# A change to a kernel

A Trainium2 kernel in Tile for eight cores. Each change is traced through the code before it is run; then its result is given, and at the end why.

## The inputs

From the reference program:

~~~python
kernel_name = 'mk_xattn_ffn_d2_seqx_r4_99bfd0'
~~~

The reference program's inputs, by name, type and shape, before any split over the cores:

~~~text
x: bfloat16 [8, 256, 256]
ctx_1024: bfloat16 [8, 256, 256]
L0_xattn_in_proj_w: bfloat16 [768, 256]
L0_xattn_in_proj_b: bfloat16 [768]
L0_xattn_out_w: bfloat16 [256, 256]
L0_xattn_out_b: bfloat16 [256]
L0_ffn_router_w: bfloat16 [16, 256]
L0_ffn_gate_up_w: bfloat16 [16, 256, 512]
L0_ffn_down_w: bfloat16 [16, 256, 256]
L0_ffn_shared_gate_w: bfloat16 [512, 256]
L0_ffn_shared_up_w: bfloat16 [512, 256]
L0_ffn_shared_down_w: bfloat16 [256, 512]
L1_xattn_Wq: bfloat16 [256, 256]
L1_xattn_bq: bfloat16 [256]
L1_xattn_Wk: bfloat16 [256, 256]
L1_xattn_bk: bfloat16 [256]
L1_xattn_Wv: bfloat16 [256, 256]
L1_xattn_bv: bfloat16 [256]
L1_xattn_Wo: bfloat16 [256, 256]
L1_xattn_bo: bfloat16 [256]
L1_ffn_W_router: bfloat16 [256, 8]
L1_ffn_b_router: bfloat16 [8]
L1_ffn_W1: bfloat16 [8, 256, 1024]
L1_ffn_b1: bfloat16 [8, 1024]
L1_ffn_W2: bfloat16 [8, 1024, 256]
L1_ffn_b2: bfloat16 [8, 256]
~~~

## The kernel

This version passes the check below. Parts that the changes do not touch are left out, as marked.

~~~python
import ml_dtypes
import numpy as np
import concourse.bass as bass
from concourse import mybir
BF = mybir.dt.bfloat16
F32 = mybir.dt.float32
F16 = mybir.dt.float16
I32 = mybir.dt.int32
A = mybir.AluOpType
ACT = mybir.ActivationFunctionType
AX = mybir.AxisListType
PS = bass.MemoryType.PSUM
ZLO, ZHI = 2.0**-60, 2.0**60
C0 = 64
# ... lines 15 to 17 left out
def fast_path(tc, nc, ins, wp, ap, tp, psM, cst, msk, zz, flg, acc1, cst_d, msk_d, io_d):
    PE, V, S, G = nc.tensor, nc.vector, nc.scalar, nc.gpsimd
    ident, tri, ones = cst[:, 0:128], cst[:, 128:256], cst[:, 256:384]
    def load(name, shape, src, eng=None, dt=BF, t=None):
        t = t if t is not None else wp.tile(shape, dt, name=name)
        (eng or nc.sync).dma_start(out=t[:], in_=src)
        return t
    def rows(n):
        return ins[n][:, :].rearrange("(b p) d -> p b d", p=128)
# ... lines 27 to 32 left out
    xb16 = load("xb16", [128, 2, 256], ins["x"][:, :, :].rearrange(tok, p=128))
    cx16 = load("cx16", [128, 2, 256], ins["ctx_1024"][:, :, :].rearrange(tok, p=128), S)
    load("cst", None, cst_d[:, :], S, t=cst)
    S.activation(out=warm[:], in_=neghalf[:], func=ACT.Exp)
    ipw = load("ipw", [128, 6, 256], rows("L0_xattn_in_proj_w"))
    br0 = load("br0", [6, 128], ins["L0_xattn_in_proj_b"][:].rearrange("(b p) -> b p", p=128))
    load("msk", None, msk_d[:, :], t=msk)
    ow0 = load("ow0", [128, 2, 256], rows("L0_xattn_out_w"))
    ob0 = load("ob0", [128, 256], ins["L0_xattn_out_b"][:].partition_broadcast(128))
    rw0 = load("rw0", [16, 256], ins["L0_ffn_router_w"][:, :])
    sg = load("sg", [128, 4, 256], rows("L0_ffn_shared_gate_w"))
    su = load("su", [128, 4, 256], rows("L0_ffn_shared_up_w"))
# ... lines 45 to 54 stand in the diff
        gu.append(load(f"gu{q}", [128, 4, 2, 512], ins["L0_ffn_gate_up_w"][4 * q : 4 * q + 4].rearrange("e (k p) f -> p e k f", p=128)))
    for q in range(4):
        dw.append(load(f"dw{q}", [128, 4, 2, 256], ins["L0_ffn_down_w"][4 * q : 4 * q + 4].rearrange("e (k p) f -> p e k f", p=128)))
    rw1 = load("rw1", [128, 2, 8], rows("L1_ffn_W_router"))
    rb1 = load("rb1", [1, 8], ins["L1_ffn_b_router"][:].unsqueeze(0))
    b2r = load("b2r", [8, 256], ins["L1_ffn_b2"][:, :])
    w1, w2 = [], []
    for e in range(8):
        wc = wp.tile([128, 4096], BF, name=f"wc{e}", tag=f"gu{e - 4}" if e > 4 else f"wc{e}")
        w1.append(wc[:, 0:2048].rearrange("p (k f) -> p k f", k=2))
        w2.append(wc[:, 2048:4096].rearrange("p (k f) -> p k f", k=8))
        nc.sync.dma_start(out=w1[e], in_=ins["L1_ffn_W1"][e].rearrange("(k p) f -> p k f", p=128))
        nc.sync.dma_start(out=w2[e], in_=ins["L1_ffn_W2"][e].rearrange("(k p) f -> p k f", p=128))
    def cp(eng, o, i):
        if eng is S:
            S.copy(out=o, in_=i)
        else:
            eng.tensor_copy(out=o, in_=i)
    def psum(shape, dt=F32):
        return psM.tile(shape, dt, name="mm", tag="mm")
    def tok_tile(nm, dt=BF, tag=None):
        return ap.tile([128, 2, 256], dt, name=nm, tag=tag or nm)
    def tgroup(dst, blocks, eng):
        pt = psum([128, len(blocks) * 128], BF)
        for i, b in enumerate(blocks):
            PE.transpose(pt[:, i * 128 : (i + 1) * 128], b, ident)
        cp(eng, dst, pt[:])
    def sqT(nm, w, eng):
        t = tok_tile(nm)
        tgroup(t[:], [w[:, b, k * 128 : (k + 1) * 128] for k in range(2) for b in range(2)], eng)
        return t
    def ln_a(xin, tb, nm):
        st = ap.tile([128, 6], F32, name=f"st{nm}{tb}")
        mv = ap.tile([128, 2], F32, name=f"mv{nm}{tb}")
        V.bn_stats(out=st[:], in_=xin[:, tb, :])
        V.bn_aggr(out=mv[:], in_=st[:])
        V.tensor_scalar(out=mv[:, 1:2], in0=mv[:, 1:2], scalar1=1e-5, scalar2=None, op0=A.add)
        G.tensor_tensor(out=mv[:, 1:2], in0=mv[:, 1:2], in1=neghalf[:], op=A.pow)
        return mv
    def ln_b(xin, xn, tb, mv):
        V.tensor_scalar(out=xn[:, tb, :], in0=xin[:, tb, :], scalar1=mv[:, 0:1], scalar2=mv[:, 1:2], op0=A.subtract, op1=A.mult)
    def trans_tok(xn, xT, tb, eng):
        pt = psum([128, 2, 128], BF)
        for k in range(2):
            PE.transpose(pt[:, k, :], xn[:, tb, k * 128 : (k + 1) * 128], ident)
        cp(eng, xT[:, :, tb * 128 : (tb + 1) * 128], pt[:])
    def cols(t, base=0):
        return lambda k, ob: t[:, k, base + ob * 128 : base + ob * 128 + 128]
    def bias_k(bcols, nm):
        bm = ap.tile([128, 2, 2], F32, name="bm" + nm)
        G.tensor_tensor(out=bm[:], in0=msk[:, 0:2].unsqueeze(2).to_broadcast([128, 2, 2]), in1=bcols.unsqueeze(1).to_broadcast([128, 2, 2]), op=A.mult)
        return bm
    def k_mm(wk):
        pks = []
        for ob in range(2):
            pk = psum([128, 256])
            for k in range(2):
                PE.matmul(pk[:], lhsT=wk(k, ob), rhs=cT[:, k, :], start=(k == 0), stop=(k == 1))
            pks.append(pk)
        return pks
    def k_ev(pk, kk, ob, bm, bcols, eng):
        for p in range(2):
            if eng is S:
                S.activation(out=kk[p][:, ob, :], in_=pk[:], func=ACT.Identity, scale=msk[:, p : p + 1], bias=bm[:, p, ob : ob + 1])
            else:
                V.tensor_scalar(out=kk[p][:, ob, :], in0=pk[:], scalar1=bcols[:, ob : ob + 1], scalar2=msk[:, p : p + 1], op0=A.add, op1=A.mult)
    def v_proj(wv, vv, eng):
        pv = psum([128, 2, 256])
        for tb in range(2):
# ... lines 124 to 130 left out
    def out_const(woT, bcols, obc, nm):
        bvb = ap.tile([128, 2, 128], BF, name="bvb" + nm)
        G.tensor_copy(out=bvb[:], in_=bcols.unsqueeze(2).to_broadcast([128, 2, 128]))
        pc = psum([128, 256])
        for k in range(2):
            PE.matmul(pc[:], lhsT=bvb[:, k, :], rhs=woT[:, k, :], start=(k == 0), stop=(k == 1))
        cb = ap.tile([128, 256], F32, name="cb" + nm)
        V.tensor_tensor(out=cb[:], in0=pc[:], in1=obc[:], op=A.add)
        return cb
    def attn_out(po, on, tb, zi):
        rz = zz[:, zi * 16 : zi * 16 + 16]
        V.reciprocal(out=rz, in_=po[:, :, 16])
        V.tensor_tensor(out=on[:, tb, :].rearrange("p (h d) -> p h d", d=16), in0=po[:, :, 0:16], in1=rz.unsqueeze(2).to_broadcast([128, 16, 16]), op=A.mult)
    def proj(oT, woT, xres, xo, tb):
        py = psum([128, 256])
        for k in range(2):
            PE.matmul(py[:], lhsT=oT[:, k, tb * 128 : (tb + 1) * 128], rhs=woT[:, k, :], start=(k == 0), stop=(k == 1))
        V.tensor_tensor(out=xo[:, tb, :], in0=py[:], in1=xres[:, tb, :], op=A.add)
    ph = psum([128, 512])
    for i in range(7):
        PE.matmul(ph[:], lhsT=hot[:, 0:128], rhs=hot[:], start=True, stop=True)
    vv0, vv1 = v_tile("0"), v_tile("1")
    cT, xn0, xT0 = tok_tile("cT"), tok_tile("xn0"), tok_tile("xT0")
    mvs = [ln_a(xb16, tb, "0") for tb in range(2)]
    ln_b(xb16, xn0, 0, mvs[0])
    for tb in range(2):
        trans_tok(cx16, cT, tb, S)
# ... lines 158 to 165 stand in the diff
    bT0 = ap.tile([128, 6], F32, name="bT0")
    cp(V, bT0[:], pb[:])
    bm0 = bias_k(bT0[:, 2:4], "0")
    for tb in range(2):
        trans_tok(xn0, xT0, tb, (V, S)[tb])
    kk0 = [tok_tile(f"kk0{p}") for p in range(2)]
    pk = k_mm(cols(ipT, 256))
    k_ev(pk[0], kk0, 0, bm0, bT0[:, 2:4], V)
    k_ev(pk[1], kk0, 1, bm0, bT0[:, 2:4], S)
    Q0 = tok_tile("Q0")
    pq = []
    for ob in range(2):
        t = psum([128, 256])
        for k in range(2):
            PE.matmul(t[:], lhsT=cols(ipT)(k, ob), rhs=xT0[:, k, :], start=(k == 0), stop=(k == 1))
        pq.append(t)
    S.activation(out=Q0[:, 0, :], in_=pq[0][:], func=ACT.Identity, bias=bT0[:, 0:1])
    V.tensor_scalar(out=Q0[:, 1, :], in0=pq[1][:], scalar1=bT0[:, 1:2], scalar2=None, op0=A.add)
    def s_mm(sp, t, kk, Q, ob, p, c, ks, qs):
        for j in (2 * t, 2 * t + 1):
            rs = slice(32 * j, 32 * j + 32)
            PE.matmul(sp[t][:, j % 2, c : c + 128], lhsT=kk[p][rs, ob, ks], rhs=Q[rs, ob, qs], start=True, stop=True)
    def half(w):
        return slice(w * 128, w * 128 + 128)
    on0, oT0, xn1, xT1 = tok_tile("on0"), tok_tile("oT0"), tok_tile("xn1"), tok_tile("xT1")
    x1, xr0 = tok_tile("x1", F32), tok_tile("xr0", F32)
    with tc.tile_pool(name="psS", bufs=2, space=PS) as psS:
        def s_tiles():
            return [psS.tile([128, 2, 512], F32, name="S", tag="S") for _ in range(2)]
        def exp(sp):
            e = tp.tile([128, 2, 512], BF, name="P")
            S.activation(out=e[:], in_=sp[:], func=ACT.Exp)
            return e
        def S0(sp, w, ts):
            for ob in range(2):
                for p in range(2):
                    for t in ts:
                        s_mm(sp, t, kk0, Q0, ob, p, (ob * 2 + p) * 128, half(w), half(w))
        def PV0(po, e, w, t):
            for j in (2 * t, 2 * t + 1):
                for ob in range(2):
                    for p in range(2):
                        c = (ob * 2 + p) * 128
                        h = ob * 8 + j * 2 + p
                        PE.matmul(po[:, h, :], lhsT=e[:, j % 2, c : c + 128], rhs=vv0[:, w, h, :], start=True, stop=True)
        spa = s_tiles()
        S0(spa, 0, (0, 1))
        ea = [exp(spa[0]), exp(spa[1])]
        for k in range(2):
            ipT_group(k, 4, 6, V)
# ... lines 216 to 257 stand in the diff
        def route_top(r, xT, rT, tb, bias):
            E = r.E
            pl = psum([128, E])
            if bias is not None:
                PE.matmul(pl[:], lhsT=ones[0:1, :], rhs=bias, start=True, stop=False)
            for k in range(2):
                PE.matmul(pl[:], lhsT=xT[:, k, half(tb)], rhs=rT[:, k, :], start=(k == 0 and bias is None), stop=(k == 1))
            return pl
        def route_init(E, nm):
            r = R()
# ... lines 268 to 276 left out
        def route_pick(r, pls, tbs, counts):
            E = r.E
            for tb in tbs:
                cp(V, r.lg[:, tb, :], pls[tb][:])
            for tb in tbs:
                V.max(out=r.mx[:, tb, :], in_=r.lg[:, tb, :])
            for tb in tbs:
                V.max_index(out=r.ix[:, tb, :], in_max=r.mx[:, tb, :], in_values=r.lg[:, tb, :])
            it = msk[:, 2 : 2 + E].unsqueeze(1).to_broadcast([128, 2, E])
            for tb in tbs:
                V.tensor_tensor(out=r.oh[:, tb], in0=it, in1=r.ix[:, tb, 0:2].unsqueeze(2).to_broadcast([128, 2, E]), op=A.is_equal)
            if counts:
                for tb in tbs:
                    V.tensor_tensor(out=r.gt[:, tb], in0=it, in1=r.ix[:, tb, 0:2].unsqueeze(2).to_broadcast([128, 2, E]), op=A.is_gt)
            for tb in tbs:
                V.tensor_tensor(out=r.mk[:, tb, :], in0=r.oh[:, tb, 0, :], in1=r.oh[:, tb, 1, :], op=A.add)
            if counts:
                for tb in tbs:
                    V.tensor_tensor(out=r.gm[:, tb, :], in0=r.gt[:, tb, 0, :], in1=r.gt[:, tb, 1, :], op=A.add)
        def route_pos(r, counts):
            pp = psum([128, 4, r.E])
            mks = [r.mk[:, t, :] for t in range(2)]
            gms = [r.gm[:, t, :] for t in range(2)] if counts else []
            seq = [[(tri, mks[0])], [(tri, mks[1]), (ones, mks[0])], [(ones, m) for m in mks], [(ones, m) for m in gms]]
            for i in range(2):
                seq[i] += [(ones, m) for m in gms]
            for i in range(4 if counts else 3):
                for n, (l, m) in enumerate(seq[i]):
                    PE.matmul(pp[:, i, :], lhsT=l, rhs=m, start=(n == 0), stop=(n == len(seq[i]) - 1))
            return pp
# ... lines 307 to 315 stand in the diff
        ioc = iota[:, 512:1536].rearrange("p (c e) -> p c e", e=16)
        Pe = [ap.tile([128, C0, 16], BF, name=f"Pe0{t}", tag=f"Pe0{t}") for t in range(2)]
        for tb in range(2):
            V.tensor_tensor(out=Pe[tb][:], in0=ioc, in1=pm0[:, tb, :].unsqueeze(1).to_broadcast([128, C0, 16]), op=A.is_equal)
        V.tensor_scalar(out=zz[:, 64:80], in0=pp0[:, 2, :], scalar1=-1.0, scalar2=C0 + 0.5, op0=A.mult, op1=A.add)
        g0 = ap.tile([128, 2, 16], F32, name="g0")
        g0b = ap.tile([128, 2, 16], BF, name="g0b")
        S.activation(out=g0[:], in_=r0.lg[:], func=ACT.Tanh, scale=0.5)
        G.tensor_scalar(out=g0b[:], in0=g0[:], scalar1=1.0, scalar2=0.5, op0=A.add, op1=A.mult)
        hs = ap.tile([128, 4, 256], BF, name="hs")
        sh = []
        def shared_mm(sb):
            ps = psum([128, 2, 256])
            for g, wT in enumerate((sgT, suT)):
                for k in range(2):
                    PE.matmul(ps[:, g, :], lhsT=wT[:, k, half(sb)], rhs=xT1[:, k, :], start=(k == 0), stop=(k == 1))
            th = tp.tile([128, 256], BF, name="ths")
            S.activation(out=th[:], in_=ps[:, 0, :], func=ACT.Silu)
            sh.append((th, ps))
# ... lines 335 to 357 stand in the diff
        def gate_up(q):
            ps = psS.tile([128, 4, 4, C0], F32, name="S", tag="S")
            for i in range(4):
                e = q * 4 + i
                for fb in range(4):
                    for k in range(2):
                        PE.matmul(ps[:, i, fb, :], lhsT=gu[q][:, i, k, fb * 128 : fb * 128 + 128], rhs=xg[:, k, e, :], start=(k == 0), stop=(k == 1))
            th = tp.tile([128, 4, 2, C0], BF, name="th")
            S.activation(out=th[:], in_=ps[:, :, 0:2, :], func=ACT.Silu)
            V.tensor_tensor(out=hT0[:, q * 4 : q * 4 + 4], in0=th[:], in1=ps[:, :, 2:4, :], op=A.mult)
        def down(g2, eng):
            py = psum([128, 2, 256])
            for g in range(2):
                for fb in range(2):
                    for i in range(2):
                        e = (g2 * 2 + g) * 2 + i
                        PE.matmul(py[64 * i : 64 * i + 64, g, :], lhsT=hT0[:, e, fb, :], rhs=dw[e // 4][:, e % 4, fb, :], start=(fb == 0), stop=(fb == 1))
            cp(eng, ys0[:, g2 * 2 : g2 * 2 + 2, :], py[:])
        pT0 = ap.tile([128, 8, 256], BF, name="pT0", tag="pT0")
        def pw_T(h, eng):
            pp = psum([128, 4, 256], BF)
            for g in range(4):
                for tb in range(2):
                    gg = h * 4 + g
                    for i in range(2):
                        PE.transpose(pp[64 * i : 64 * i + 64, g, half(tb)], Pw[tb][:, :, 2 * gg + i], ident)
            cp(eng, pT0[:, h * 4 : h * 4 + 4, :], pp[:])
        gate_up(0)
        V.tensor_tensor(out=Pw[0][:], in0=Pe[0][:], in1=g0b[:, 0, :].unsqueeze(1).to_broadcast([128, C0, 16]), op=A.mult)
        gate_up(1)
        V.tensor_tensor(out=Pw[1][:], in0=Pe[1][:], in1=g0b[:, 1, :].unsqueeze(1).to_broadcast([128, C0, 16]), op=A.mult)
# ... lines 389 to 442 stand in the diff
        def S1(sp, r, t):
            qb, ob = rounds[r]
            for p in range(2):
                for kb in range(2):
                    s_mm(sp, t, kk1, Q1, ob, p, (p * 2 + kb) * 128, half(kb), half(qb))
        def PV1(po, e, r, t):
            qb, ob = rounds[r]
            for j in (2 * t, 2 * t + 1):
                for p in range(2):
                    h = ob * 8 + j * 2 + p
                    for kb in range(2):
                        PE.matmul(po[:, h, :], lhsT=e[:, j % 2, (p * 2 + kb) * 128 : (p * 2 + kb) * 128 + 128], rhs=vv1[:, kb, h, :], start=(kb == 0), stop=(kb == 1))
        pos = [psum([128, 16, 17]) for _ in range(2)]
        sp = s_tiles()
# ... lines 457 to 463 stand in the diff
        for r in range(4):
            po = pos[rounds[r][0]]
            nsp, nes = None, []
            if r < 3:
                nsp = s_tiles()
            for t in range(2):
                if r < 3:
# ... lines 471 to 505 stand in the diff
    shp, base = {}, {}
    Pk = [ap.tile([128, 2, 512], BF, name=f"Pk{t}", tag=("Pe00", "Pe01")[t]) for t in range(2)]
    Pu = [ap.tile([128, 512], BF, name=f"Pu{t}", tag=("xn0", "xT0")[t]) for t in range(2)]
    for tb in range(2):
        for k in range(2):
            V.tensor_scalar(out=Pk[tb][:, k, :], in0=iota[:, 0:512], scalar1=sl[:, tb, k : k + 1], scalar2=None, op0=A.is_equal)
        V.tensor_tensor(out=Pu[tb][:], in0=Pk[tb][:, 0, :], in1=Pk[tb][:, 1, :], op=A.add)
    xgp = ap.tile([128, 2, 768], BF, name="xgp", tag="ipT")
    G.memset(xgp[:, :, 512:768], 0.0)
    pxs = [psE.tile([128, 512], F32, name="E", tag="E") for _ in range(2)]
    for tb in range(2):
        for db in range(2):
            PE.matmul(pxs[db][:], lhsT=xn3[:, tb, db * 128 : (db + 1) * 128], rhs=Pu[tb][:], start=(tb == 0), stop=(tb == 1))
    pys = [psum([128, 2, 256]) for _ in range(2)]
    for t in pys:
        S.activation(out=t[:].rearrange("p a b -> p (a b)"), in_=iota[:, 0:512], func=ACT.Copy)
    for en, eng in zip(ETS, (PE, S, V)):
        _, vals = nc.values_load_multi_w_load_instructions(nb[0:1, :], engines=[en], min_val=0, max_val=512, skip_runtime_bounds_check_because=WHY)
        base[en] = vals[8:16]
        shp[en] = [eng.shape_register(e) for e in range(8)]
        for e in range(0, 8, 4):
            eng.move_shape(shp[en][e : e + 4], [[(1, vals[i])] for i in range(e, e + 4)])
    tP, tS, tV = [shp[en] for en in ETS]
    bS, bV = base[ETS[1]], base[ETS[2]]
    cp(S, xgp[:, 0, 0:512], pxs[0][:])
    cp(V, xgp[:, 1, 0:512], pxs[1][:])
    yt1 = wp.tile([128, 2, 768], BF, name="yt1", tag="ipw")
    xge, hTs = [None] * 8, [None] * 8
    def grab(e):
        xge[e] = ap.tile([128, 2, 256], BF, name=f"xge{e}", tag=("Pw00", "Pw01", "on0", "oT0")[e % 4])
        V.tensor_copy(out=xge[e][:], in_=xgp[:, :, bass.ds(bV[e], 256)])
    def stage1(e):
        hT = hTs[e] = ap.tile([128, 8, 256], BF, name=f"hT1{e}", tag=("pT0", "ys0", "hT0")[e % 3])
        for f2 in range(4):
            ps = psE.tile([128, 2, 256], F32, name="E", tag="E")
            for i in range(2):
                fb = f2 * 2 + i
                for k in range(2):
# ... lines 544 to 550 stand in the diff
                    V.tensor_scalar(out=hT[:, fb, :].shape_from_register(tV[e]), in0=ps[:, i, :].shape_from_register(tV[e]), scalar1=b, scalar2=0.0, op0=A.add, op1=A.max)
    def stage2(e):
        py = pys[e % 2]
# ... lines 554 to 563 stand in the diff
    wbT = ap.tile([8, 2, 128], BF, name="wbT")
# ... lines 565 to 611 stand in the diff
    for e in range(8):
        if e + 2 < 8:
# ... lines 614 to 620 stand in the diff
        pp = psum([128, 2, 256], BF)
        for c in range(2):
            for db in range(2):
                o = (c2 * 2 + c) * 128
                PE.transpose(pp[:, c, db * 128 : (db + 1) * 128], yt1[:, db, o : o + 128], ident)
# ... lines 626 to 633 stand in the diff
    nc = tc.nc
    PE, V, S, G = nc.tensor, nc.vector, nc.scalar, nc.gpsimd
    PS = bass.MemoryType.PSUM
    ident = cst[:, 0:128]
    with (
        tc.tile_pool(name="sw", bufs=1) as wp,
        tc.tile_pool(name="sx", bufs=2) as xp,
        tc.tile_pool(name="sS", bufs=2, space=PS) as psS,
        tc.tile_pool(name="sM", bufs=2, space=PS) as psM,
        tc.tile_pool(name="sA", bufs=2, space=PS) as psA,
    ):
        def load(name, shape, src, pool=wp):
# ... lines 646 to 648 left out
        def rows(n):
            return ins[n][:, :].rearrange("(b p) d -> p b d", p=128)
        tok = "o (b p) d -> p (o b) d"
        xb = load("x", [128, 2, 256], ins["x"][:, :, :].rearrange(tok, p=128))
        cx = load("c", [128, 2, 256], ins["ctx_1024"][:, :, :].rearrange(tok, p=128))
        ipw = load("ipw", [128, 6, 256], rows("L0_xattn_in_proj_w"))
        ow0 = load("ow0", [128, 2, 256], rows("L0_xattn_out_w"))
        a1 = [load("a" + n, [128, 2, 256], rows("L1_xattn_" + n)) for n in ("Wq", "Wk", "Wv", "Wo")]
        sg = load("sg", [128, 4, 256], rows("L0_ffn_shared_gate_w"))
        su = load("su", [128, 4, 256], rows("L0_ffn_shared_up_w"))
        sd = load("sd", [128, 2, 512], rows("L0_ffn_shared_down_w"))
        rw0 = load("rw0", [16, 256], ins["L0_ffn_router_w"][:, :])
        rw1 = load("rw1", [128, 2, 8], rows("L1_ffn_W_router"))
        rb1 = load("rb1", [128, 8], ins["L1_ffn_b_router"][:].partition_broadcast(128))
        brow = wp.tile([70, 128], BF, name="s_brow")
# ... lines 664 to 670 left out
        ob0 = load("ob0", [128, 256], ins["L0_xattn_out_b"][:].partition_broadcast(128))
# ... lines 672 to 679 left out
        def sqT(nm, w, nb, nk=2):
            t = wp.tile([128, nk, nb * 128], BF, name="s_" + nm)
            tblocks([t[:, k, b * 128 : b * 128 + 128] for k in range(nk) for b in range(nb)], [w[:, b, k * 128 : k * 128 + 128] for k in range(nk) for b in range(nb)])
            return t
        bT = wp.tile([128, 72], F32, name="s_bT")
        pb = psM.tile([128, 72], BF, name="s_t", tag="t")
        PE.transpose(pb[:, 0:70], brow[:], cst[0:70, 0:70])
        PE.transpose(pb[:, 70:72], bq1[:], cst[0:2, 0:2])
        S.copy(out=bT[:], in_=pb[:])
# ... lines 689 to 779 left out
        woT0 = sqT("woT0", ow0, 2)
        a1T = [sqT(f"a1T{i}", w, 2) for i, w in enumerate(a1)]
        sgT = sqT("sgT", sg, 4)
        suT = sqT("suT", su, 4)
        sdT = sqT("sdT", sd, 2, 4)
# ... lines 785 to 789 left out
        def cols(t, base=0):
            return lambda k, ob: t[:, k, base + ob * 128 : base + ob * 128 + 128]
        x1 = attention(norm(xb, "0"), cols(ipT), cols(ipT, 256), lambda k: ipT[:, k, 512:768], 0, 2, bv0, woT0, ob0, xb, 1, "0")
        xT1 = norm(x1, "1")
# ... lines 794 to 796 left out
        S.activation(out=wt[:], in_=lg[:], func=ACT.Tanh, scale=0.5)
        V.tensor_scalar(out=wt[:], in0=wt[:], scalar1=1.0, scalar2=0.5, op0=A.add, op1=A.mult)
        V.tensor_tensor(out=mk[:], in0=oh[:, 0], in1=oh[:, 1], op=A.add)
        V.tensor_tensor(out=wt[:], in0=wt[:], in1=mk[:], op=A.mult)
        x2 = wp.tile([128, 2, 256], F32, name="s_x2")
# ... lines 802 to 813 left out
        for half in range(2):
# ... lines 815 to 829 left out
        x3 = attention(norm(x2, "2"), cols(a1T[0]), cols(a1T[1]), lambda k: a1T[2][:, k, :], 70, 4, bv1, a1T[3], ob1, x2, 2, "1")
        xT3 = norm(x3, "3")
        lg, mx, oh = route(xT3, rw1, 8, rb1, "1")
        dx = wp.tile([128, 2], F32, name="s_dx")
        wk = wp.tile([128, 2, 2], F32, name="s_wk")
        V.tensor_tensor(out=dx[:], in0=mx[:, :, 1], in1=mx[:, :, 0], op=A.subtract)
        S.activation(out=dx[:], in_=dx[:], func=ACT.Exp)
        V.tensor_scalar(out=wk[:, 0, :], in0=dx[:], scalar1=1.0, scalar2=None, op0=A.add)
        V.reciprocal(out=wk[:, 0, :], in_=wk[:, 0, :])
        V.tensor_tensor(out=wk[:, 1, :], in0=dx[:], in1=wk[:, 0, :], op=A.mult)
        V.tensor_tensor(out=oh[:], in0=oh[:], in1=wk[:].unsqueeze(3).to_broadcast([128, 2, 2, 8]), op=A.mult)
        w1t = wp.tile([128, 2, 8], F32, name="s_w1t")
        V.tensor_tensor(out=w1t[:], in0=oh[:, 0], in1=oh[:, 1], op=A.add)
        with tc.For_i(0, 8) as e:
# ... lines 844 to 847 left out
            for f2 in range(4):
                ps = psS.tile([128, 2, 256], F32, name="s_s", tag="s")
                for f in range(2):
                    fb = f2 * 2 + f
                    for k in range(2):
                        PE.matmul(ps[:, f, :], lhsT=a[:, k, fb * 128 : fb * 128 + 128], rhs=xT3[:, k, :], start=(k == 0), stop=(k == 1))
                for f in range(2):
                    fb = f2 * 2 + f
                    S.activation(out=hT[:, fb, :], in_=ps[:, f, :], func=ACT.Relu, bias=bT[:, bass.ds(e * 8 + (6 + fb), 1)])
            for t in range(2):
                pa = psA.tile([128, 256], F32, name="s_a", tag="a")
                y = xp.tile([128, 256], F32, name="s_y")
                for fb in range(8):
                    PE.matmul(pa[:], lhsT=hT[:, fb, t * 128 : t * 128 + 128], rhs=b[:, fb, :], start=(fb == 0), stop=(fb == 7))
                V.tensor_tensor(out=y[:], in0=pa[:], in1=b2[:], op=A.add)
                V.scalar_tensor_tensor(out=x3[:, t, :], in0=y[:], scalar=w1t[:, t, bass.ds(e, 1)], in1=x3[:, t, :], op0=A.mult, op1=A.add)
        G.tensor_copy(out=res[:], in_=x3[:])
def kernel(tc, ins, outs):
# ... lines 866 to 869 left out
    cst_np[:, 128:256] = np.triu(np.ones((128, 128)))
# ... lines 871 to 875 left out
    msk_np[:, 1] = 0.25 * (par == 1)
    io_np = np.zeros((128, 1536), dtype=np.float16)
    io_np[:, 0:512] = np.arange(1, 513)
    io_np[:, 512:1536] = np.repeat(np.arange(1, 65), 16)
    cst_d = nc.inline_tensor(cst_np.astype(ml_dtypes.bfloat16), name="cst_tab")
    msk_d = nc.inline_tensor(msk_np, name="msk_tab")
    io_d = nc.inline_tensor(io_np, name="iota_tab")
    with tc.tile_pool(name="op", bufs=1) as op:
# ... lines 884 to 889 stand in the diff
            tc.tile_pool(name="wp", bufs=1) as wp,
            tc.tile_pool(name="ap", bufs=1) as ap,
            tc.tile_pool(name="tp", bufs=4) as tp,
            tc.tile_pool(name="psM", bufs=4, space=PS) as psM,
            tc.manual_schedule(),
        ):
            fast_path(tc, nc, ins, wp, ap, tp, psM, cst, msk, zz, flg, acc1, cst_d, msk_d, io_d)
# ... lines 897 to 908 stand in the diff
~~~

## The check

Each version is built for the chip and then run in the instruction-level simulator with its race detector on. The run must end, and the outputs must be finite and agree with the reference within bounds. A version can fail by a data race, a semaphore race, a deadlock, NaN or inf, wrong values, a read of memory that it has not written, or a refusal by the build. The simulator fills memory that was never written with NaN and refuses most reads of bytes that still belong to an earlier tile. Tile gives a tile its slot at its first write; tiles of one tag take their slots in the order in which the code first writes them, while other ready work may be reordered; a deadlock over slots is found when the kernel is built. The race detector takes semaphore waits and drains, with what follows from them, as order. Queue order serves between TensorE's matmuls and transposes, except in the row-tile case below; on another engine it does not order a compute instruction's write after an earlier compute instruction's read, whatever the distance. It also counts as data races, when nothing orders them, two engines on one PSUM bank and 32-partition quadrant, reads included; two matmuls from different row tiles of one tiling mode into one bank and quadrant; and two Pool instructions in which different Q7 cores both read or both write the same 16 partitions, the cores being counted from each operand's start partition. A wait on an engine's compute instruction covers its earlier compute instructions. Most reads of SBUF or PSUM bytes last written under another tensor's name are refused, padding included.

## Change 1, to the kernel above

~~~diff
--- before.py
+++ after.py
@@ -45,10 +45,11 @@
     iota = load("iota", [128, 1536], io_d[:, :], dt=F16)
     sd = load("sd", [128, 2, 512], rows("L0_ffn_shared_down_w"))
     w1aw = [load("a1" + n, [128, 2, 256], rows("L1_xattn_" + n)) for n in ("Wq", "Wk", "Wv", "Wo")]
-    brow = wp.tile([70, 128], BF, name="brow")
+    brow = wp.tile([6, 128], BF, name="brow")
+    brb = wp.tile([64, 128], BF, name="brb")
     for i, n in enumerate(("L1_xattn_bq", "L1_xattn_bk", "L1_xattn_bv")):
         nc.sync.dma_start(out=brow[2 * i : 2 + 2 * i, :], in_=ins[n][:].rearrange("(b p) -> b p", p=128))
-    nc.sync.dma_start(out=brow[6:70, :], in_=ins["L1_ffn_b1"][:, :].rearrange("e (b p) -> (e b) p", p=128))
+    nc.sync.dma_start(out=brb[:], in_=ins["L1_ffn_b1"][:, :].rearrange("e (b p) -> (e b) p", p=128))
     ob1 = load("ob1", [128, 256], ins["L1_xattn_bo"][:].partition_broadcast(128))
     gu, dw = [], []
     for q in range(4):
@@ -158,8 +159,8 @@
     ipT = ap.tile([128, 2, 768], BF, name="ipT", tag="ipT")
     def ipT_group(k, b0, b1, eng):
         tgroup(ipT[:, k, b0 * 128 : b1 * 128], [ipw[:, b, k * 128 : (k + 1) * 128] for b in range(b0, b1)], eng)
+    ln_b(xb16, xn0, 1, mvs[1])
     ipT_group(0, 0, 4, V)
-    ln_b(xb16, xn0, 1, mvs[1])
     ipT_group(1, 0, 4, S)
     pb = psum([128, 6], BF)
     PE.transpose(pb[:], br0[:], cst[0:6, 0:6])
@@ -216,42 +217,38 @@
         v_proj(lambda k: ipT[:, k, 512:768], vv0, V)
         spb = s_tiles()
         S0(spb, 1, (0,))
+        eb = [exp(spb[0])]
+        woT0 = sqT("woT0", ow0, V)
         po0 = psum([128, 16, 17])
         PV0(po0, ea[0], 0, 0)
-        eb = [exp(spb[0])]
+        cb0 = out_const(woT0, bT0[:, 4:6], ob0, "0")
+        for tb in range(2):
+            G.tensor_tensor(out=xr0[:, tb, :], in0=xb16[:, tb, :], in1=cb0[:], op=A.add)
         S0(spb, 1, (1,))
         PV0(po0, ea[1], 0, 1)
         eb.append(exp(spb[1]))
         attn_out(po0, on0, 0, 0)
-        woT0 = sqT("woT0", ow0, V)
-        cb0 = out_const(woT0, bT0[:, 4:6], ob0, "0")
-        for tb in range(2):
-            G.tensor_tensor(out=xr0[:, tb, :], in0=xb16[:, tb, :], in1=cb0[:], op=A.add)
-        trans_tok(on0, oT0, 0, V)
         po1 = psum([128, 16, 17])
         PV0(po1, eb[0], 1, 0)
-        proj(oT0, woT0, xr0, x1, 0)
+        trans_tok(on0, oT0, 0, V)
         PV0(po1, eb[1], 1, 1)
         S.activation(out=warm[:], in_=eb[1][:, 0, 0:1], func=ACT.Silu)
+        proj(oT0, woT0, xr0, x1, 0)
+        attn_out(po1, on0, 1, 1)
         mva = ln_a(x1, 0, "1")
-        attn_out(po1, on0, 1, 1)
-        trans_tok(on0, oT0, 1, S)
-        ln_b(x1, xn1, 0, mva)
-        proj(oT0, woT0, xr0, x1, 1)
-        mvb = ln_a(x1, 1, "1")
-        trans_tok(xn1, xT1, 0, S)
+        trans_tok(on0, oT0, 1, V)
         rT0 = ap.tile([128, 2, 16], BF, name="rT0")
         pr = psum([128, 2, 16], BF)
         for k in range(2):
             PE.transpose(pr[:, k, :], rw0[:, k * 128 : (k + 1) * 128], cst[0:16, 0:16])
         cp(S, rT0[:], pr[:])
+        proj(oT0, woT0, xr0, x1, 1)
+        ln_b(x1, xn1, 0, mva)
+        mvb = ln_a(x1, 1, "1")
+        trans_tok(xn1, xT1, 0, V)
         sgT = ap.tile([128, 2, 512], BF, name="sgT")
         tgroup(sgT[:], [sg[:, b, k * 128 : (k + 1) * 128] for k in range(2) for b in range(4)], S)
         ln_b(x1, xn1, 1, mvb)
-        suT = ap.tile([128, 2, 512], BF, name="suT")
-        psu = psum([128, 8, 128], BF)
-        for i in range(4):
-            PE.transpose(psu[:, i, :], su[:, i % 4, (i // 4) * 128 : (i // 4 + 1) * 128], ident)
         trans_tok(xn1, xT1, 1, V)
         class R:
             pass
@@ -307,9 +304,8 @@
         r0 = route_init(16, "0")
         pls = [route_top(r0, xT1, rT0, tb, None) for tb in range(2)]
         route_pick(r0, pls, (0, 1), False)
-        for i in range(4, 8):
-            PE.transpose(psu[:, i, :], su[:, i % 4, (i // 4) * 128 : (i // 4 + 1) * 128], ident)
-        cp(S, suT[:], psu[:].rearrange("p a b -> p (a b)"))
+        suT = ap.tile([128, 2, 512], BF, name="suT")
+        tgroup(suT[:], [su[:, b, k * 128 : (k + 1) * 128] for k in range(2) for b in range(4)], S)
         pp0 = route_pos(r0, False)
         pm0 = ap.tile([128, 2, 16], F16, name="pm0")
         V.tensor_tensor(out=pm0[:], in0=r0.mk[:], in1=pp0[:, 0:2, :], op=A.mult)
@@ -335,23 +331,29 @@
         def shared_ev(sb):
             th, ps = sh[sb]
             V.tensor_tensor(out=hs[:, sb, :], in0=th[:], in1=ps[:, 1, :], op=A.mult)
-        for sb in range(3):
-            shared_mm(sb)
+        bT = ap.tile([128, 6], F32, name="bT")
+        pb = psum([128, 6], BF)
+        PE.transpose(pb[:], brow[:], cst[0:6, 0:6])
+        cp(S, bT[:], pb[:])
+        bm1 = bias_k(bT[:, 2:4], "1")
+        a1T = [sqT("a1T0", w1aw[0], S), sqT("a1T1", w1aw[1], S)]
+        shared_mm(0)
         xg = ap.tile([128, 2, 16, C0], BF, name="xg0")
-        pxs = [psS.tile([128, 2, 8, C0], F32, name="S", tag="S") for _ in range(2)]
-        for tb in range(2):
-            for db in range(2):
-                for h in range(2):
-                    PE.matmul(pxs[db][:, h], lhsT=xn1[:, tb, db * 128 : (db + 1) * 128], rhs=Pe[tb][:, :, h * 8 : h * 8 + 8].rearrange("p c e -> p e c"), start=(tb == 0), stop=(tb == 1))
+        pxs = [[psum([128, 8, C0]) for _ in range(2)], [psS.tile([128, 8, C0], F32, name="S", tag="S") for _ in range(2)]]
         for h in range(2):
-            cp(S, xg[:, 0, h * 8 : h * 8 + 8, :], pxs[0][:, h])
-            cp(V, xg[:, 1, h * 8 : h * 8 + 8, :], pxs[1][:, h])
-        for sb in range(3):
-            shared_ev(sb)
-        sdT = ap.tile([128, 4, 256], BF, name="sdT")
-        tgroup(sdT[:], [sd[:, b, s * 128 : (s + 1) * 128] for s in range(4) for b in range(2)], S)
+            for tb in range(2):
+                for db in range(2):
+                    PE.matmul(pxs[h][db][:], lhsT=xn1[:, tb, db * 128 : (db + 1) * 128], rhs=Pe[tb][:, :, h * 8 : h * 8 + 8].rearrange("p c e -> p e c"), start=(tb == 0), stop=(tb == 1))
+            cp(S, xg[:, 0, h * 8 : h * 8 + 8, :], pxs[h][0][:])
+            cp(V, xg[:, 1, h * 8 : h * 8 + 8, :], pxs[h][1][:])
+        shared_ev(0)
+        shared_mm(1)
+        shared_ev(1)
+        shared_mm(2)
+        shared_ev(2)
         shared_mm(3)
         shared_ev(3)
+        sdT = ap.tile([128, 4, 256], BF, name="sdT")
         Pw = [ap.tile([128, C0, 16], BF, name=f"Pw0{t}", tag=f"Pw0{t}") for t in range(2)]
         hT0 = ap.tile([128, 16, 2, C0], BF, name="hT0", tag="hT0")
         ys0 = ap.tile([128, 8, 256], BF, name="ys0", tag="ys0")
@@ -389,54 +391,45 @@
         down(0, S)
         gate_up(2)
         pw_T(0, S)
+        tgroup(sdT[:], [sd[:, b, s * 128 : (s + 1) * 128] for s in range(4) for b in range(2)], S)
         gate_up(3)
         S.activation(out=warm[:], in_=hT0[:, 15, 0, 0:1], func=ACT.Exp)
         down(1, V)
-        pa0 = psum([128, 2, 256])
+        pw_T(1, S)
+        down(2, V)
+        pms = [psum([128, 256]) for _ in range(2)]
         for tb in range(2):
             for sb in range(4):
-                PE.matmul(pa0[:, tb, :], lhsT=hs[:, sb, half(tb)], rhs=sdT[:, sb, :], start=(sb == 0), stop=(sb == 3))
-        V.tensor_tensor(out=x1[:], in0=pa0[:], in1=x1[:], op=A.add)
-        pw_T(1, S)
-        down(2, V)
+                PE.matmul(pms[tb][:], lhsT=hs[:, sb, half(tb)], rhs=sdT[:, sb, :], start=(sb == 0), stop=False)
         down(3, S)
         x2, xr1 = tok_tile("x2", F32), tok_tile("xr1", F32, tag="xr0")
         xn2, xT2 = tok_tile("xn2"), tok_tile("xT2")
         Q1 = tok_tile("Q1", tag="Q0")
-        bT = ap.tile([128, 70], F32, name="bT")
-        mvs = []
-        pms = [psum([128, 256]) for _ in range(2)]
-        for tb in range(2):
+        kk1 = [tok_tile(f"kk1{p}", tag=f"kk0{p}") for p in range(2)]
+        def scat(tb):
             for g in range(8):
-                PE.matmul(pms[tb][:], lhsT=pT0[:, g, half(tb)], rhs=ys0[:, g, :], start=(g == 0), stop=(g == 7))
+                PE.matmul(pms[tb][:], lhsT=pT0[:, g, half(tb)], rhs=ys0[:, g, :], start=False, stop=(g == 7))
             V.tensor_tensor(out=x2[:, tb, :], in0=pms[tb][:], in1=x1[:, tb, :], op=A.add)
-            mvs.append(ln_a(x2, tb, "2"))
-        pb = psum([128, 70], BF)
-        PE.transpose(pb[:], brow[:], cst[0:70, 0:70])
-        cp(S, bT[:], pb[:])
-        bm1 = bias_k(bT[:, 2:4], "1")
-        a1T = [None] * 4
-        a1T[1] = sqT("a1T1", w1aw[1], S)
-        a1T[0] = sqT("a1T0", w1aw[0], S)
-        kk1 = [tok_tile(f"kk1{p}", tag=f"kk0{p}") for p in range(2)]
-        ln_b(x2, xn2, 0, mvs[0])
-        trans_tok(xn2, xT2, 0, V)
-        pk = k_mm(cols(a1T[1]))
-        for ob in range(2):
-            k_ev(pk[ob], kk1, ob, bm1, None, S)
-        ln_b(x2, xn2, 1, mvs[1])
-        trans_tok(xn2, xT2, 1, V)
-        def q1(tb):
+        def q1(tb, eng):
             t = psum([128, 2, 128])
             for ob in range(2):
                 for k in range(2):
                     PE.matmul(t[:, ob, :], lhsT=cols(a1T[0])(k, ob), rhs=xT2[:, k, half(tb)], start=(k == 0), stop=(k == 1))
             for ob in range(2):
                 V.tensor_scalar(out=Q1[:, ob, half(tb)], in0=t[:, ob, :], scalar1=bT[:, ob : ob + 1], scalar2=None, op0=A.add)
-        q1(0)
-        q1(1)
-        a1T[2] = sqT("a1T2", w1aw[2], V)
+        scat(0)
+        mva = ln_a(x2, 0, "2")
+        scat(1)
+        pk = k_mm(cols(a1T[1]))
+        for ob in range(2):
+            k_ev(pk[ob], kk1, ob, bm1, None, S)
+        a1T.append(sqT("a1T2", w1aw[2], S))
+        ln_b(x2, xn2, 0, mva)
+        mvb = ln_a(x2, 1, "2")
+        trans_tok(xn2, xT2, 0, V)
+        q1(0, V)
         v_proj(lambda k: a1T[2][:, k, :], vv1, V)
+        ln_b(x2, xn2, 1, mvb)
         on1, oT1, xn3, xT3 = tok_tile("on1"), tok_tile("oT1"), tok_tile("xn3", tag="xn1"), tok_tile("xT3", tag="xT1")
         x3 = tok_tile("x3", F32, tag="x1")
         rounds = [(qb, ob) for qb in range(2) for ob in range(2)]
@@ -457,7 +450,9 @@
         for t in range(2):
             S1(sp, 0, t)
         es = [exp(sp[0]), exp(sp[1])]
-        a1T[3] = sqT("a1T3", w1aw[3], V)
+        trans_tok(xn2, xT2, 1, V)
+        q1(1, V)
+        a1T.append(sqT("a1T3", w1aw[3], V))
         cb1 = out_const(a1T[3], bT[:, 4:6], ob1, "1")
         for tb in range(2):
             G.tensor_tensor(out=xr1[:, tb, :], in0=x2[:, tb, :], in1=cb1[:], op=A.add)
@@ -471,35 +466,37 @@
                     S1(nsp, r + 1, t)
                     nes.append(exp(nsp[t]))
                 PV1(po, es[t], r, t)
+                if r == 2 and t == 0:
+                    trans_tok(on1, oT1, 0, V)
+                if r == 2 and t == 1:
+                    proj(oT1, a1T[3], xr1, x3, 0)
+                    mva = ln_a(x3, 0, "3")
+                    ln_b(x3, xn3, 0, mva)
+                if r == 3 and t == 0:
+                    trans_tok(xn3, xT3, 0, V)
             if r == 1:
                 attn_out(pos[0], on1, 0, 2)
-            if r == 2:
-                trans_tok(on1, oT1, 0, V)
-                proj(oT1, a1T[3], xr1, x3, 0)
-                mva = ln_a(x3, 0, "3")
             es = nes
         r1 = route_init(8, "1")
         attn_out(pos[1], on1, 1, 3)
-        ln_b(x3, xn3, 0, mva)
-        trans_tok(xn3, xT3, 0, S)
+        pl0 = route_top(r1, xT3, rw1, 0, rb1[:])
         trans_tok(on1, oT1, 1, S)
-        pl0 = route_top(r1, xT3, rw1, 0, rb1[:])
+        route_pick(r1, [pl0], (0,), True)
         proj(oT1, a1T[3], xr1, x3, 1)
         mvb = ln_a(x3, 1, "3")
-        route_pick(r1, [pl0], (0,), True)
         ln_b(x3, xn3, 1, mvb)
-        trans_tok(xn3, xT3, 1, S)
+        trans_tok(xn3, xT3, 1, V)
         pl1 = route_top(r1, xT3, rw1, 1, rb1[:])
         route_pick(r1, [None, pl1], (1,), True)
         pp1 = route_pos(r1, True)
         oh1 = r1.oh
         nb = ap.tile([1, 16], I32, name="nb")
-        V.tensor_scalar(out=nb[:, 0:8], in0=pp1[0:1, 2, :], scalar1=1.0, scalar2=None, op0=A.max)
-        V.tensor_copy(out=nb[:, 8:16], in_=pp1[0:1, 3, :])
         so = ap.tile([128, 2, 2, 8], F32, name="so")
         sl = ap.tile([128, 2, 2], F32, name="sl")
         V.tensor_tensor(out=so[:], in0=oh1[:], in1=pp1[:, 0:2, :].unsqueeze(2).to_broadcast([128, 2, 2, 8]), op=A.mult)
+        V.tensor_scalar(out=nb[:, 0:8], in0=pp1[0:1, 2, :], scalar1=1.0, scalar2=None, op0=A.max)
         V.reduce_sum(out=sl[:], in_=so[:], axis=AX.X)
+        V.tensor_copy(out=nb[:, 8:16], in_=pp1[0:1, 3, :])
     psE = tc.alloc_tile_pool(name="psE", bufs=4, space=PS)
     WHY = "counts and bases of 256 tokens with two picks each: 0..512 by construction"
     ETS = (mybir.EngineType.PE, mybir.EngineType.Activation, mybir.EngineType.DVE)
@@ -544,7 +541,7 @@
                     PE.matmul(ps[:, i, :].shape_from_register(tP[e]), lhsT=w1[e][:, k, fb * 128 : fb * 128 + 128], rhs=xge[e][:, k, :].shape_from_register(tP[e]), start=(k == 0), stop=(k == 1))
             for i in range(2):
                 fb = f2 * 2 + i
-                b = bT[:, 6 + e * 8 + fb : 7 + e * 8 + fb]
+                b = bTb[:, e * 8 + fb : e * 8 + fb + 1]
                 if f2 % 2:
                     S.activation(out=hT[:, fb, :].shape_from_register(tS[e]), in_=ps[:, i, :].shape_from_register(tS[e]), func=ACT.Relu, bias=b)
                 else:
@@ -554,10 +551,11 @@
         for db in range(2):
             for fb in range(8):
                 PE.matmul(py[:, db, :].shape_from_register(tP[e]), lhsT=w2[e][:, fb, db * 128 : (db + 1) * 128], rhs=hTs[e][:, fb, :].shape_from_register(tP[e]), start=(fb == 0), stop=(fb == 7))
-        if e % 2:
+        if e % 2 or e == 4:
             S.copy(out=yt1[:, :, bass.ds(bS[e], 256)], in_=py[:])
         else:
             V.tensor_copy(out=yt1[:, :, bass.ds(bV[e], 256)], in_=py[:])
+    bTb = ap.tile([128, 64], F32, name="bTb")
     wk1 = ap.tile([128, 2, 2], F32, name="wk1")
     dx = ap.tile([128, 2], F32, name="dx")
     Pc = wp.tile([128, 2, 512], BF, name="Pc", tag="sg")
@@ -565,47 +563,46 @@
     we = ap.tile([128, 2, 2, 8], F32, name="we")
     wb = ap.tile([128, 2, 8], BF, name="wb")
     pT1 = wp.tile([128, 4, 256], BF, name="pT1", tag="su")
+    zc = ap.tile([128, 80], F32, name="zc")
+    bad = ap.tile([128, 80], BF, name="bad")
     def side(i):
         if i == 0:
+            pb = psum([128, 64], BF)
+            PE.transpose(pb[:], brb[:], cst[0:64, 0:64])
+            cp(S, bTb[:], pb[:])
+        elif i == 1:
             G.tensor_tensor(out=dx[:], in0=r1.mx[:, :, 1], in1=r1.mx[:, :, 0], op=A.subtract)
-            S.activation(out=dx[:], in_=dx[:], func=ACT.Exp)
-            G.tensor_scalar(out=wk1[:, :, 0], in0=dx[:], scalar1=1.0, scalar2=None, op0=A.add)
-            V.reciprocal(out=wk1[:, :, 0], in_=wk1[:, :, 0])
-            G.tensor_tensor(out=wk1[:, :, 1], in0=dx[:], in1=wk1[:, :, 0], op=A.mult)
+            S.activation(out=dx[:], in_=dx[:], func=ACT.Tanh, scale=0.5)
+            G.tensor_scalar(out=wk1[:, :, 1], in0=dx[:], scalar1=1.0, scalar2=0.5, op0=A.add, op1=A.mult)
+            G.tensor_scalar(out=wk1[:, :, 0], in0=dx[:], scalar1=-1.0, scalar2=-0.5, op0=A.add, op1=A.mult)
             G.tensor_tensor(out=we[:], in0=oh1[:], in1=wk1[:].unsqueeze(3).to_broadcast([128, 2, 2, 8]), op=A.mult)
             G.tensor_tensor(out=wb[:], in0=we[:, :, 0, :], in1=we[:, :, 1, :], op=A.add)
-        elif i in (1, 2):
-            tb = i - 1
-            Pj = tp.tile([128, 2, 512], BF, name="P")
-            for k in range(2):
-                V.tensor_scalar(out=Pj[:, k, :], in0=Pk[tb][:, k, :], scalar1=wk1[:, tb, k : k + 1], scalar2=None, op0=A.mult)
-            G.tensor_tensor(out=Pc[:, tb, :], in0=Pj[:, 0, :], in1=Pj[:, 1, :], op=A.add)
-        elif i == 3:
+            G.tensor_scalar(out=zc[:], in0=zz[:], scalar1=ZLO, scalar2=ZHI, op0=A.max, op1=A.min)
+            G.tensor_tensor(out=zc[:], in0=zz[:], in1=zc[:], op=A.subtract)
+            G.tensor_scalar(out=bad[:], in0=zc[:], scalar1=0.0, scalar2=None, op0=A.not_equal)
+            for tb in range(2):
+                Pj = tp.tile([128, 2, 512], BF, name="P")
+                for k in range(2):
+                    G.tensor_scalar(out=Pj[:, k, :], in0=Pk[tb][:, k, :], scalar1=wk1[:, tb, k : k + 1], scalar2=None, op0=A.mult)
+                G.tensor_tensor(out=Pc[:, tb, :], in0=Pj[:, 0, :], in1=Pj[:, 1, :], op=A.add)
+        elif i == 4:
             pw = psum([8, 2, 128], BF)
             for tb in range(2):
                 PE.transpose(pw[:, tb, :], wb[:, tb, :], ident)
             cp(S, wbT[:], pw[:])
-            pf = psum([1, 1])
-            zc = ap.tile([128, 80], F32, name="zc")
-            bad = ap.tile([128, 80], F32, name="bad")
-            bs = ap.tile([128, 1], BF, name="bs")
-            V.tensor_scalar(out=zc[:], in0=zz[:], scalar1=ZLO, scalar2=ZHI, op0=A.max, op1=A.min)
-            V.tensor_tensor(out=bad[:], in0=zz[:], in1=zc[:], op=A.not_equal)
-            with nc.allow_low_precision("a count of at most 80"):
-                V.reduce_sum(out=bs[:], in_=bad[:], axis=AX.X)
-            PE.matmul(pf[:], lhsT=bs[:], rhs=ones[:, 0:1], start=True, stop=True)
-            V.tensor_copy(out=flg[:], in_=pf[:])
-        elif i == 4:
-            pp = psum([128, 4, 256], BF)
-            for tb in range(2):
-                for c in range(4):
-                    PE.transpose(pp[:, c, half(tb)], Pc[:, tb, c * 128 : (c + 1) * 128], ident)
-            cp(S, pT1[:], pp[:])
-        elif i == 5:
-            pa1 = psum([128, 2, 256])
-            for tb in range(2):
-                PE.matmul(pa1[:, tb, :], lhsT=wbT[:, tb, :], rhs=b2r[:], start=True, stop=True)
-            V.tensor_tensor(out=x3[:], in0=pa1[:], in1=x3[:], op=A.add)
+            pf = psum([1, 80])
+            PE.matmul(pf[:], lhsT=ones[:, 0:1], rhs=bad[:], start=True, stop=True)
+            V.reduce_sum(out=flf[:], in_=pf[:], axis=AX.X)
+            V.tensor_copy(out=flg[:], in_=flf[:])
+        elif i in (6, 7):
+            tb = i - 6
+            pp = psum([128, 4, 128], BF)
+            for c in range(4):
+                PE.transpose(pp[:, c, :], Pc[:, tb, c * 128 : (c + 1) * 128], ident)
+            cp((S, V)[tb], pT1[:, :, half(tb)], pp[:])
+    flf = ap.tile([1, 1], F32, name="flf")
+    side(0)
+    side(1)
     grab(0)
     grab(1)
     stage1(0)
@@ -614,7 +611,8 @@
             grab(e + 2)
         if e < 7:
             stage1(e + 1)
-        side(e)
+        if e > 1:
+            side(e)
         stage2(e)
     ys = wp.tile([128, 4, 256], BF, name="ys", tag="sd")
     for c2 in range(2):
@@ -626,8 +624,9 @@
         cp((S, V)[c2], ys[:, c2 * 2 : c2 * 2 + 2, :], pp[:])
     for tb in range(2):
         pm = psE.tile([128, 256], F32, name="E", tag="E")
+        PE.matmul(pm[:], lhsT=wbT[:, tb, :], rhs=b2r[:], start=True, stop=False)
         for c in range(4):
-            PE.matmul(pm[:], lhsT=pT1[:, c, half(tb)], rhs=ys[:, c, :], start=(c == 0), stop=(c == 3))
+            PE.matmul(pm[:], lhsT=pT1[:, c, half(tb)], rhs=ys[:, c, :], start=False, stop=(c == 3))
         V.tensor_tensor(out=acc1[:, tb, :], in0=pm[:], in1=x3[:, tb, :], op=A.add)
     psE.release()
 def safe_path(tc, ins, res, cst, msk):
@@ -884,6 +883,7 @@
         zz = op.tile([128, 80], F32, name="zz")
         flg = op.tile([1, 1], I32, name="flg")
         acc1 = op.tile([128, 2, 256], BF, name="acc1")
+        every = [op.tile([128, 8, 256], BF, name=f"every{i}") for i in range(2)]
         cst = op.tile([128, 384], BF, name="cst")
         msk = op.tile([128, 18], F32, name="msk")
         with (
@@ -897,12 +897,11 @@
         unsafe = nc.values_load(flg[0:1, 0:1], min_val=0, max_val=16384, skip_runtime_bounds_check_because="a count of at most 128 x 80 flags by construction")
         with tc.If(unsafe > 0):
             safe_path(tc, ins, acc1, cst, msk)
-        every = op.tile([128, 8, 512], BF, name="every")
-        mf = acc1[:].rearrange("p a b -> p (a b)")
-        with tc.collective(replica_groups=[list(range(8))], shared_outs=[every[:]], sems=1) as cc:
-            (recv,) = cc.sems
-            cc.remote_dma_broadcast_einops(every[:], mf, remote_sem=recv, repeat="R p f -> S p R f")
-            cc.wait_inc(recv, 16, acquire=[every[:]])
-        ev = every[:].rearrange("p r (b d) -> p r b d", b=2)
-        for i, eng in enumerate((nc.sync, nc.scalar)):
-            eng.dma_start(out=out[4 * i : 4 * i + 4].rearrange("r (b p) d -> p r b d", p=128), in_=ev[:, 4 * i : 4 * i + 4])
+        with tc.collective(replica_groups=[list(range(8))], shared_outs=[t[:] for t in every], sems=2) as cc:
+            for i in range(2):
+                cc.remote_dma_broadcast_einops(every[i][:], acc1[:, i, :], remote_sem=cc.sems[i], repeat="R p f -> S p R f")
+            for i in range(2):
+                cc.wait_inc(cc.sems[i], 16, acquire=[every[i][:]])
+        for i in range(2):
+            for h, eng in enumerate((nc.sync, nc.scalar)):
+                eng.dma_start(out=out[4 * h : 4 * h + 4, i * 128 : i * 128 + 128, :].rearrange("r p d -> p r d"), in_=every[i][:, 4 * h : 4 * h + 4, :])
~~~

### Trace

1. The diff, hunk by hunk.
 - Loads: `brow` shrinks to [6,128]; new `brb` [64,128] takes the `b1` rows.
 - `ln_b(xb16, xn0, 1, ...)` moves before `ipT_group(0, ...)`.
 - Layer-0 attention: `woT0`, `cb0`, `xr0`, the transposes and `proj` are reordered; the split `psu` goes.
 - `suT` becomes one `tgroup`.
 - `bT` [128,6], `bm1` and `a1T[0..1]` move early; `pxs` becomes two psM and two psS tiles; the shared work is interleaved.
 - `sdT` is filled late; the shared down product opens the groups `pms[tb]`, which `scat` continues.
 - Layer-1 attention: token block 1 of `xT2`/`Q1` is made after the first scores; output work goes inside rounds 2 and 3.
 - `nb` order; `bTb`; the engine of expert 4's copy; `side` rewritten; the `b2` product folded into the last group.
 - `every` becomes two tiles in `op`, made early; two broadcasts, two semaphores, four output DMAs.

2. Biases. Is every bias byte written under the name that reads it? `brow` rows 0:2, 2:4 and 4:6 come from three DMAs for i = 0, 1, 2. `PE.transpose(pb[:], brow[:], cst[0:6, 0:6])` gives [128,6], an even run of BF elements. Readers use `bT[:, ob]`, `bT[:, 2:4]` and `bT[:, 4:6]`. `brb` rows are e*8+b; after its transpose, `bTb[:, e * 8 + fb : e * 8 + fb + 1]` picks that column. The first is e=0, fb=0, column 0; the last is column 63. `bTb` and `flf` are bound before `side(0)`, which precedes `stage1(0)`. This closes.

3. Layer 0, psM (4 slots, one bank each). `po0` is live while `out_const` uses `pc`; two slots suffice for those. `PV0(po0, ea[1], 0, 1)` precedes `attn_out(po0, on0, 0, 0)`. Then `po1` and the transpose of `on0` block 0 are live together. `attn_out(po1, on0, 1, 1)` follows `PV0(po1, eb[1], 1, 1)`, and `trans_tok(on0, oT0, 1, V)` follows that. `xr0` is written by GpSimd from `xb16` and `cb0`, both SBUF, before `proj`. `tp` tag "P" holds `ea` and `eb`, four of four, and the next user comes after their PV matmuls. No cycle appears.

4. `suT`. The removed code put block i at `su[:, i % 4, (i // 4) * 128 ...]`; `for k in range(2) for b in range(4)` gives the same order. The PSUM tile is 1024 × 2 B = 2048 B, one bank. Closed.

5. `pxs`. Each [128,8,64] F32 tile is 2048 B; the psS tag is 4096 B per slot. At h=0 the tiles live in psM are the `ps` of `shared_mm(0)` and two `pxs`: three. At h=1 both psS slots are used; `spa` and `spb` were last read by their `exp`. For h, tb=0 starts and tb=1 stops, each db in its own tile. The ScalarE and VectorE copies read different tiles, hence different banks. `shared_mm(1)` needs a slot: the three live tiles leave the fourth, and neither `shared_ev(0)` nor the h=0 copies depend on it. `sh[sb]` is appended for 0, 1, 2, 3 before each `shared_ev`.

6. `pms` groups held open across other work. Can another start clear them? Order: `down(2, V)`, then sb=0..3 with `start=(sb == 0), stop=False`, then `down(3, S)`, then `scat` with `start=False`. The Trainium skill's PSUM page says a `first_mm` matmul clears the whole 2 KiB bank over its quadrants, so sharing a bank would destroy the partial sum. Here each `pms` tile has its own bank, and `down(3)` takes a third. All 256 columns had their bits set at sb=0, so g=0..7 adds. `x2 = pms + x1` equals the earlier sum, where `x1` itself had taken the shared part. `x1`'s slot is next taken by `x3` after both `scat` reads.
 Slots after that: `k_mm` takes two while `pms` are two; `sqT("a1T2")` then needs one, freed by `scat`'s VectorE reads issued earlier. Not a cycle.

7. `sdT` and `a1T`. `sdT` is written after `pw_T(0, S)` and read only after `down(2, V)`. `a1T` starts as entries 0 and 1, gains 2 before `v_proj` and 3 before `out_const(a1T[3], ...)`. Indices hold.

8. Layer-1 rounds: (0,0), (0,1), (1,0), (1,1). Does a score read `Q1` block 1 before it exists? `S1(sp, 0, t)` and round 1 use qb=0. Round 2's scores are issued at r=1, after `q1(1, V)`. At r=2 `on1` block 0 already comes from `attn_out(pos[0], ...)` at r=1. `pos[1]` is first written at r=2, so one or two slots are held and the transpose and `proj` fit. `xT3` block 0 is written at r=3 t=0, before `route_top(..., 0, ...)`. `es` and `nes` take four "P" slots; a round's pair is freed by PV1 before the next pair needs it.

9. `side(1)`. With t = tanh(dx/2), `(t + 1) * 0.5` is sigmoid(dx), the second pick's weight; `(t - 1) * -0.5` is its complement. Both match the softmax of two. All GpSimd operands are SBUF, all start at partition 0, so core k stays on its own partitions. The flag: `zc = zz - clamp(zz)`; in range gives 0, zero or infinity a nonzero. `bad` is 0/1 in BF, exact. `pf` [1,80] sums partitions, then VectorE reduces one F32 PSUM row to `flf`, with no low-precision output. The largest count, 10240, is under 16384. The Trainium skill does not say whether Pool accepts `not_equal` in this form; that stays a small doubt.

10. `side(2..7)`. i = 2, 3, 5 do nothing. At i=4 `pw` and `pf` join the two `pys`: four slots exactly, each evacuated by ScalarE or VectorE without needing a further slot. At 6 and 7 the halves of `pT1` are filled, `pp` being [128,4,128]. `Pc` was written in `side(1)`.

11. Last group. `PE.matmul(pm[:], lhsT=wbT[:, tb, :], rhs=b2r[:], start=True, stop=False)` has K=8 and the rest K=128. Are these different row tiles of one mode? K=8 sits at row 0 in a small tile; K=128 is the full array, another mode. Every later one has `start=False`, so the `b2` term is added once, replacing the removed add to `x3`.

12. Expert 4 on ScalarE. Its 256-wide write to `yt1` overlaps its neighbours', and order matters for the padding columns. Experts 3, 4, 5 are now all ScalarE, writing one tile at register offsets; the framework tracks those accesses and adds the waits. The values do not change.

13. Space. `every` is now made before `wp` and `ap`, 2 × 4096 = 8192 B. Byte sums from printed shapes: `wp` about 112400, `ap` about 70500, `tp` 14336 (8192 + 4096 + 2048), `op` about 10400. The total is about 207600 of about 212800 B. It fits, with about 5 KiB left; a few small tiles are in omitted lines, so the sum is not exact.

14. Collective. Each broadcast sends `acc1[:, i, :]` [128,256] into `every[i]` [128,8,256], with its own semaphore waited to 16, the count the old single broadcast used. No wait can be met by the other's increments. Each output DMA writes rows `4h:4h+4`, `i*128:i*128+128`, four disjoint quarters; `"r p d -> p r d"` matches the source. Early allocation also keeps a peer's write out of `wp` or `ap` bytes still in use.

15. Weighing. No certain fault was found. The riskiest new access is the open `pms` accumulation across `down(3, S)`; `psum([128, 256])` giving each its own bank closes it. Remaining doubt: the Pool comparison and the tight space. The forecast is that the version passes.

Verdict before the run: it passes the check (chance of passing: 77 in 100).

### Result

The version was refused by the build.

~~~text
AssertionError: tensor_scalar on nc.gpsimd: op0=not_equal and op1=bypass must each be one of bypass, add, subtract, mult, max, min, is_equal, is_gt, is_ge, is_le, is_lt, the Pool engine's TENSOR_SCALAR op set (neuron-cc: NCC_IXCG966 "Instruction engine check failed (Pool)"; a bit-vector op pair is a Vector-engine-only form there, NCC_IBIR766). not_equal and the bit-vector ops run on nc.vector.tensor_scalar; divide, pow, mod and abs_max on neither engine's tensor_scalar
~~~

## Trying a fix

Step 9 already doubted this: the message's `op0=not_equal` on `nc.gpsimd` is the `G.tensor_scalar` writing `bad` in `side(1)`, its `bypass` the missing second op. A repair needs an allowed engine; the message names `nc.vector.tensor_scalar`. Other printed Pool `tensor_scalar` calls use `add`, `mult`, `max`, `min`.

~~~diff
--- before.py
+++ after.py
@@ -580,5 +580,5 @@
             G.tensor_scalar(out=zc[:], in0=zz[:], scalar1=ZLO, scalar2=ZHI, op0=A.max, op1=A.min)
             G.tensor_tensor(out=zc[:], in0=zz[:], in1=zc[:], op=A.subtract)
-            G.tensor_scalar(out=bad[:], in0=zc[:], scalar1=0.0, scalar2=None, op0=A.not_equal)
+            V.tensor_scalar(out=bad[:], in0=zc[:], scalar1=0.0, scalar2=None, op0=A.not_equal)
             for tb in range(2):
                 Pj = tp.tile([128, 2, 512], BF, name="P")
~~~

VectorE takes the comparison. `zc` and `bad` stay in SBUF with their shapes, and Tile adds the wait on the GpSimd subtraction; GpSimd needs nothing from `bad`, so no cycle arises. No tile or byte is added. The remaining risk is a fault that the early assertion hid: the space estimate of about 207600 of about 212800 bytes, the open `pms` groups, or the two broadcasts. The patch itself looks safe, so passing is likelier than not. Chance of passing: 77 in 100.

The patched version passed the check.

The run confirms that the build accepts `not_equal` on VectorE and that the change passes with it; the version was not run on a chip. The patch cures the fault. It gives up the comparison's move to GpSimd: VectorE now waits there for GpSimd's subtraction. "A repair needs an allowed engine" is too narrow: an op of Pool's set, such as `is_equal` with the count inverted, is another route.

## Why change 1 failed

The rule comes from the message: a tensor_scalar on GpSimd takes only ops of the Pool set, and VectorE's form takes more. Before the change the comparison was `V.tensor_tensor(out=bad[:], in0=zz[:], in1=zc[:], op=A.not_equal)`, a two-tensor op on VectorE, so the Pool set did not apply. The change altered the engine and the instruction form together. The subtraction it put in front may stay on GpSimd.

On a chip. The build refuses this version, so no program exists and nothing reaches a chip.

The trace in hindsight. Step 9 reached the line and left the op's legality as a small doubt, and step 15 called the `pms` accumulation the riskiest new access. Step 9 checked memories, start partitions and arithmetic, but took the op on the new engine as probable. The diff showed the warning: `not_equal` moves from `V.tensor_tensor` to `G.tensor_scalar`, a new engine and a new instruction form together, and no other printed GpSimd tensor_scalar uses that op.

Step 13's sum for `wp` and `ap` includes tiles whose lines are omitted, so "It fits" was not established from the page; the patched version keeps those allocations, and its build went through. Step 14's remark that early allocation keeps a peer's write out of `wp` or `ap` bytes is not shown either: by the check's rule a tile gets its slot at its first write, not at the `op.tile` call, and `every` came from the pool `op` before the change too.

To carry over. When a change moves an elementwise op to GpSimd or turns a tensor_tensor into a tensor_scalar, check each op name against that engine's set for that instruction form: Pool's tensor_scalar takes `is_equal` but not `not_equal`.
